# A change to a kernel

A Trainium2 kernel in raw Bass. Each change is traced through the code before it is run; then its result is given, and at the end why.

## The kernel

This version passes the check below. Parts that the changes do not touch are left out, as marked.

~~~python
from contextlib import ExitStack
import concourse.bass as bass
from concourse import mybir
F32 = mybir.dt.float32
BF16 = mybir.dt.bfloat16
I32 = mybir.dt.int32
U32 = mybir.dt.uint32
ALU = mybir.AluOpType
ACT = mybir.ActivationFunctionType
AX_X = mybir.AxisListType.X
P = 128
GROUPS = 2
NB = P // GROUPS
QUAD = 4
NQ = NB // QUAD
SPQ = 8
# ... lines 17 to 27 stand in the diff
        ps_agg = bank[0:2]
# ... lines 29 to 69 stand in the diff
        s_const = sem("s_const")
        s_prep = sem("s_prep")
        s_prepe = sem("s_prepe")
        s_bn = sem("s_bn")
        s_st = sem("s_st")
        s_pc = sem("s_pc")
        s_xs = sem("s_xs")
        s_m1 = sem("s_m1")
        s_ae = sem("s_ae")
        s_rn = sem("s_rn")
        s_th = sem("s_th")
        s_ht = sem("s_ht")
        s_x1 = sem("s_x1")
        s_b2 = sem("s_b2")
        s_v2 = sem("s_v2")
        s_pr = sem("s_pr")
        s_r2 = sem("s_r2")
        s_keep = sem("s_keep")
        s_xt = sem("s_xt")
        s_xe = sem("s_xe")
        s_lg = sem("s_lg")
        s_l1 = sem("s_l1")
        s_l2 = sem("s_l2")
# ... lines 93 to 105 stand in the diff
            body(first)
            if last - first > 1:
                with eng.Fori(first + 1, last) as J:
                    body(J)
        @block.sync
        def _(sp):
            for dst, src in ((eW_sb[:, :], eW), (Wx_sb[:, :], Wx), (Wh_sb[:, :], Wh),
                             (gw_sb[:, :], gate_w), (bcol[:, :], b.rearrange("(u o) -> u o", o=1)),
                             (gb_bc[:, :], gate_b.rearrange("(o e) -> o e", o=1).broadcast_to([P, NE]))):
                sp.dma_start(dst, src).then_inc(s_w, 16)
            def quad(J, u, Q):
                if not (isinstance(Q, int) and Q < UN):
                    sp.wait_ge(s_m1, Q - UN + 1)
                xv = xq[:, u, :].rearrange("p (b d) -> p b d", b=QUAD)
                av = aq[:, u, :].rearrange("p (b d) -> p b d", b=QUAD)
                sp.dma_start(xv, x_bt[:, bass.ds(QUAD * Q, QUAD), :]).then_inc(s_ld[u], 16)
                sp.dma_start(av, a_bt[:, bass.ds(QUAD * Q, QUAD), :]).then_inc(s_ld[u], 16)
            def tiles(u, TQ, g, q):
                if not (isinstance(TQ, int) and TQ < UN):
                    sp.wait_ge(s_x1, TQ - UN + 1)
                for tp in range(2):
                    dst = x2r[tp * NB:(tp + 1) * NB, u, :].rearrange("p (i d) -> p i d", i=QUAD)
                    sp.dma_start(dst, x_tb[tp, g, :, bass.ds(QUAD * q, QUAD), :]).then_inc(s_x2[u], 16)
            def b1(J):
# ... lines 130 to 143 stand in the diff
            g = nc.gpsimd
            g.memset(ident[:, :], 0.0).then_inc(s_pc, 1)
            g.memset(mhalf[:, :], -0.5)
            g.memset(eps_ln[:, :], LN_EPS)
            pool.wait_ge(s_pc, 1)
            g.affine_select(out=ident[:, :], in_=ident[:, :], compare_op=ALU.not_equal, fill=1.0, base=0,
# ... lines 150 to 157 stand in the diff
                g.tensor_scalar(sc[:, 0, :], nrm[:, h, :], GNN_EPS, None, ALU.max).then_inc(s_pc, 1)
                pool.wait_ge(s_pc, c + 1)
                g.tensor_tensor(sc[:, 2, :], sc[:, 0, :], sc[:, 1, :], ALU.mult).then_inc(s_pc, 1)
                pool.wait_ge(s_pc, c + 2)
                g.tensor_tensor(sc[:, 3, :], sc[:, 0, :], sc[:, 2, :], ALU.mult).then_inc(s_pc, 1)
                pool.wait_ge(s_pc, c + 3)
                g.tensor_tensor(sc[:, 4, :], sc[:, 3, :], mhalf[:, :], ALU.pow).then_inc(s_pc, 1)
                pool.wait_ge(s_pc, c + 4)
                if not (isinstance(Q, int) and Q < 2):
                    pool.wait_ge(s_m1, Q - 1)
                g.tensor_tensor(xs[:, h, :].rearrange("p (b d) -> p b d", b=QUAD),
                                xq[:, u, :].rearrange("p (b d) -> p b d", b=QUAD),
                                sc[:, 4, :].rearrange("p (b o) -> p b o", o=1).broadcast_to([P, QUAD, P]),
# ... lines 171 to 177 stand in the diff
                g.tensor_tensor(ve2[:, h, :], mvs[:, h, :, 1], eps_ln[:, :], ALU.add).then_inc(s_pr, 1)
                pool.wait_ge(s_pr, TQ + 1)
                g.tensor_tensor(rs2[:, bass.ds(QUAD * TQ, QUAD)], ve2[:, h, :], mhalf[:, :],
                                ALU.pow).then_inc(s_r2, 1)
                pool.wait_ge(s_ix, TQ + 1)
                g.tensor_copy(top_v[:, bass.ds(QUAD * TQ, QUAD), :], mx8[:, h, :, 0:2])
                g.tensor_copy(top_i[:, bass.ds(QUAD * TQ, QUAD), :], ix8[:, h, :, 0:2]).then_inc(s_kt, 1)
            def b1(J):
                for u in range(UN):
                    scale(u, UN * J + u)
            loop(pool, 0, NQ // UN, b1)
            def b2(J):
                for u in range(UN):
                    if not (isinstance(J, int) and J == 0 and u == 0):
                        keep((u + 1) % 2, UN * J + u - 1)
                    scale(u, NQ + UN * J + u)
# ... lines 194 to 200 left out
        def _(pe):
            mm = nc.tensor.matmul
            pe.wait_ge(s_w, 16 * 6)
            pe.wait_ge(s_const, 1)
            mm(bank[7][:, 0:P], eW_sb[:, :], center[:, :], start=True, stop=True).then_inc(s_prep, 1)
            pe.wait_ge(s_prepe, 1)
            mm(bank[7][:, P:2 * P], eWcT[:, :], Wx_sb[:, :], start=True, stop=True)
            mm(bank[7][:, 2 * P:2 * P + NE], center[:, :], gw_sb[:, :], start=True, stop=True).then_inc(s_prep, 1)
            pe.wait_ge(s_prepe, 2)
            def agg(u, Q, j):
                if j == 0:
                    pe.wait_ge(s_xs, Q + 1)
                    if not (isinstance(Q, int) and Q < 2):
                        pe.wait_ge(s_ae, Q - 1)
# ... lines 215 to 240 left out
            def steps(RQ, fresh, h_tile, TQ, agg_u, aggQ):
# ... lines 242 to 244 left out
                i = mm(bankr[:, :], Ec[:, :], AX[:, bass.ds(SPQ * RQ, SPQ), :], start=True, stop=True,
                       skip_group_check=True)
                if fresh:
                    i.then_inc(s_rn, 1)
                for k in range(SPQ):
                    S = SPQ * RQ + k
                    if not (fresh and k == 0):
                        pe.wait_ge(s_th, S)
                        prev = HT[:, (u_of[0] + (0 if k else 1)) % 2, ((k - 1) % SPQ) * NB:((k - 1) % SPQ + 1) * NB]
                        mm(bankr[:, k * NB:(k + 1) * NB], Wh_sb[:, :], prev, start=False, stop=True,
                           skip_group_check=True).then_inc(s_rn, 1)
# ... lines 256 to 265 left out
            def b1(J):
# ... lines 267 to 270 left out
            pe.wait_ge(s_ae, NQ)
            def b2(J):
# ... lines 273 to 280 left out
            pe.wait_ge(s_ae, 2 * NQ)
# ... lines 282 to 291 left out
        def _(act):
            a = nc.scalar.activation
            act.wait_ge(s_prep, 1)
            nc.scalar.copy(eWcT[:, :], bank[7][:, 0:P]).then_inc(s_prepe, 1)
            act.wait_ge(s_prep, 2)
            nc.scalar.copy(Ec[:, :], bank[7][:, P:2 * P])
            nc.scalar.copy(gwc[:, :], bank[7][:, 2 * P:2 * P + NE]).then_inc(s_prepe, 1)
            def agg_out(u, Q, g, q):
                act.wait_ge(s_m1, Q + 1)
                nc.scalar.copy(AX[:, g * P:(g + 1) * P, bass.ds(QUAD * q, QUAD)],
                               ps_agg[u % 2][:, :].rearrange("p (b t) -> p t b", b=QUAD)).then_inc(s_ae, 1)
            def x1T_out(h, TQ):
# ... lines 304 to 306 left out
                nc.scalar.copy(x1T[:, h, :], ps_xt[:, :]).then_inc(s_xe, 1)
            def steps(u, RQ, TQ, aggu, aggQ, aggq):
                for k in range(SPQ):
# ... lines 310 to 313 left out
                    a(HT[:, u % 2, k * NB:(k + 1) * NB], ps_rnn[u % 2][:, k * NB:(k + 1) * NB], ACT.Tanh,
                      bias=bcol[:, :]).then_inc(s_th, 1)
# ... lines 316 to 319 left out
            def b1(J):
# ... lines 321 to 323 left out
            def b2(J):
# ... lines 325 to 336 left out
        def _(dve):
            v = nc.vector
            def stats(u, Q):
                n = Q + 1
                h = u % 2
                dve.wait_ge(s_ld[u], (Q - u) * 8 + 32)
                if not (isinstance(Q, int) and Q < 2):
                    dve.wait_ge(s_xs, Q - 1)
# ... lines 345 to 352 left out
            def tile_a(u, h, TQ):
# ... lines 354 to 358 left out
                v.tensor_tensor(x1s[:, h, :], ps_ht[:, :], x2r[:, u, :], ALU.add).then_inc(s_x1, 1)
# ... lines 360 to 370 left out
            def tile_c(u, h, TQ):
                dve.wait_ge(s_lg, TQ + 1)
                dve.wait_ge(s_r2, TQ + 1)
                v.tensor_tensor(lgs[:, h, :, :], ps_lg[:, 0:QUAD * NE].rearrange("p (i e) -> p i e", i=QUAD),
                                rs2[:, bass.ds(QUAD * TQ, QUAD)].rearrange("p (i o) -> p i o", o=1)
                                .broadcast_to([P, QUAD, NE]), ALU.mult).then_inc(s_l1, 1)
                dve.wait_ge(s_l1, TQ + 1)
                v.tensor_tensor(lgs[:, h, :, :], lgs[:, h, :, :],
                                gb_bc[:, :].rearrange("p (o e) -> p o e", o=1).broadcast_to([P, QUAD, NE]),
                                ALU.add).then_inc(s_l2, 1)
# ... lines 381 to 390 left out
            def b1(J):
# ... lines 392 to 395 left out
            def b2(J):
                for u in range(UN):
# ... lines 398 to 402 left out
                    stats(u, NQ + UN * J + u)
                    if not start:
                        tile_c(*t)
            loop(dve, 0, NQ // UN, b2)
            def b3(J):
                for u in range(UN):
                    t = (u - 1) % UN, (u + 1) % 2, NQ + UN * J + u - 1
                    tile_a(*t)
                    tile_b(*t)
                    tile_c(*t)
            loop(dve, 0, NQ // UN, b3)
            t = UN - 1, 1, 2 * NQ - 1
            tile_a(*t)
# ... lines 416 to 574 stand in the diff
    import numpy as _np
    import concourse.bacc as _bacc
    from concourse import mybir as _mybir
    from concourse.bass_utils import run_bass_kernel_spmd as _run
    nc = _bacc.Bacc("TRN2", target_bir_lowering=False, num_devices=1)
    arrays, args = {}, []
    for name in _INS:
        a = _np.ascontiguousarray(inputs[name])
        arrays[f"in_{name}_dram"] = a
        args.append(nc.dram_tensor(f"in_{name}_dram", a.shape, _mybir.dt.from_np(a.dtype), kind="ExternalInput").ap())
    args.append(nc.dram_tensor("out_0_dram", inputs['x'].shape, F32, kind="ExternalOutput").ap())
    build(nc, *args)
    r = _run(nc, [arrays], core_ids=[0])
    return r.results[0]["out_0_dram"]
~~~

## The check

Each version is built for the chip and then run in the instruction-level simulator with its race detector on. The run must end, and the outputs must be finite and agree with the reference within bounds. A version can fail by a data race, a semaphore race, a deadlock, NaN or inf, wrong values, a read of memory that it has not written, or a refusal by the build. The simulator fills memory that was never written with NaN and refuses most reads of bytes that still belong to an earlier tile.

## Change 1, to the kernel above

~~~diff
--- before.py
+++ after.py
@@ -17,11 +17,21 @@
 UN = 4
 GNN_EPS = 1e-7
 LN_EPS = 1e-5
+C_RSTD, C_NMR, C_W1, C_W2, C_POS2, C_TOKEN = range(P, P + 6)
+W_A = P + 6
+W_B = W_A + P
+NOWHERE = 1 << 16
 def build(nc, x, adj, eW, Wx, Wh, b, gate_w, gate_b, w1, b1, w2, b2, gamma, beta, out):
     NE, _, F = w1.shape
+    NBLK = P + NE
+    NQUAD = NBLK // QUAD
+    NIT = NBLK + 8
     with ExitStack() as ctx:
         def sb(name, shape, dt=F32):
             return ctx.enter_context(nc.sbuf_tensor(name, shape, dt))
+        front = ExitStack()
+        def fsb(name, shape, dt=F32):
+            return front.enter_context(nc.sbuf_tensor(name, shape, dt))
         def sem(name):
             return ctx.enter_context(nc.semaphore(name))
         bank = [ctx.enter_context(nc.psum_tensor(f"bank{i}", [P, 512], F32)) for i in range(8)]
@@ -29,41 +39,42 @@
         ps_rnn = bank[2:4]
         ps_ht, ps_xt, ps_lg = bank[4], bank[5], bank[6]
         ident = sb("ident", [P, P])
-        center = sb("center", [P, P])
-        eW_sb = sb("eW_sb", [P, P])
-        Wx_sb = sb("Wx_sb", [P, P])
-        Wh_sb = sb("Wh_sb", [P, P])
-        bcol = sb("bcol", [P, 1])
-        gw_sb = sb("gw_sb", [P, NE])
-        gb_bc = sb("gb_bc", [P, NE])
-        eWcT = sb("eWcT", [P, P])
-        Ec = sb("Ec", [P, P])
-        gwc = sb("gwc", [P, NE])
         mhalf = sb("mhalf", [P, QUAD])
         eps_ln = sb("eps_ln", [P, QUAD])
-        xq = sb("xq", [P, UN, QUAD * P])
-        aq = sb("aq", [P, UN, QUAD * P])
-        xs = sb("xs", [P, 2, QUAD * P])
-        AX = sb("AX", [P, GROUPS * P, NB])
-        HT = sb("HT", [P, 2, QUAD * P])
-        x2r = sb("x2r", [P, UN, QUAD * P])
-        x1s = sb("x1s", [P, 2, QUAD * P])
-        x1T = sb("x1T", [P, 2, QUAD * P])
-        R0 = sb("R0", [P, P, P])
-        bnb = sb("bnb", [P, 2, QUAD, 6])
-        mv = sb("mv", [P, 2, QUAD, 2])
-        nrm = sb("nrm", [P, 2, QUAD])
-        sc = sb("sc", [P, 5, QUAD])
-        bnb2 = sb("bnb2", [P, 2, QUAD, 6])
+        rows = sb("rows", [P, P, W_A])
         mv2 = sb("mv2", [P, P, 2])
         rs2 = sb("rs2", [P, P])
-        ve2 = sb("ve2", [P, 2, QUAD])
-        lgs = sb("lgs", [P, 2, QUAD, NE])
-        mvs = sb("mvs", [P, 2, QUAD, 2])
-        mx8 = sb("mx8", [P, 2, QUAD, 8])
-        ix8 = sb("ix8", [P, 2, QUAD, 8], U32)
         top_v = sb("top_v", [P, P, 2])
         top_i = sb("top_i", [P, P, 2])
+        filler = sb("filler", [P, W_B])
+        center = fsb("center", [P, P])
+        eW_sb = fsb("eW_sb", [P, P])
+        Wx_sb = fsb("Wx_sb", [P, P])
+        Wh_sb = fsb("Wh_sb", [P, P])
+        bcol = fsb("bcol", [P, 1])
+        gw_sb = fsb("gw_sb", [P, NE])
+        gb_bc = fsb("gb_bc", [P, NE])
+        eWcT = fsb("eWcT", [P, P])
+        Ec = fsb("Ec", [P, P])
+        gwc = fsb("gwc", [P, NE])
+        xq = fsb("xq", [P, UN, QUAD * P])
+        aq = fsb("aq", [P, UN, QUAD * P])
+        xs = fsb("xs", [P, 2, QUAD * P])
+        AX = fsb("AX", [P, GROUPS * P, NB])
+        HT = fsb("HT", [P, 2, QUAD * P])
+        x2r = fsb("x2r", [P, UN, QUAD * P])
+        x1s = fsb("x1s", [P, 2, QUAD * P])
+        x1T = fsb("x1T", [P, 2, QUAD * P])
+        bnb = fsb("bnb", [P, 2, QUAD, 6])
+        mv = fsb("mv", [P, 2, QUAD, 2])
+        nrm = fsb("nrm", [P, 2, QUAD])
+        sc = fsb("sc", [P, 5, QUAD])
+        bnb2 = fsb("bnb2", [P, 2, QUAD, 6])
+        ve2 = fsb("ve2", [P, 2, QUAD])
+        lgs = fsb("lgs", [P, 2, QUAD, NE])
+        mvs = fsb("mvs", [P, 2, QUAD, 2])
+        mx8 = fsb("mx8", [P, 2, QUAD, 8])
+        ix8 = fsb("ix8", [P, 2, QUAD, 8], U32)
         s_ld = [sem(f"s_ld{i}") for i in range(UN)]
         s_x2 = [sem(f"s_x2{i}") for i in range(UN)]
         s_w = sem("s_w")
@@ -93,13 +104,17 @@
         s_mx = sem("s_mx")
         s_ix = sem("s_ix")
         s_kt = sem("s_kt")
+        s_fill = sem("s_fill")
+        s_fv = sem("s_fv")
+        dram_a = nc.dram_tensor("rows_by_first", [NBLK * P, W_A], F32)
+        dram_b = nc.dram_tensor("rows_by_second", [NBLK * P, W_B], F32)
         x_bt = x.rearrange("b l d -> l b d")
         a_bt = adj.rearrange("b l m -> l b m")
         x_tb = x.rearrange("(g b) (i two) d -> two g b i d", g=GROUPS, two=2)
         o_tb = out.rearrange("(g b) (i two) d -> two g b i d", g=GROUPS, two=2)
-        front = ExitStack()
         block = front.enter_context(nc.Block())
         def hold(eng, semaphore, value):
+            value = value if isinstance(value, int) else eng.to_reg(value)
             eng.wait_ge(s_const, 1)
             eng.wait_ge(semaphore, value)
         def loop(eng, first, last, body):
@@ -130,14 +145,24 @@
                 for u in range(UN):
                     quad(J, u, UN * J + u)
             loop(sp, 0, NQ // UN, b1)
+            def fill(J):
+                n = NBLK // 8
+                for dram, w in ((dram_a, W_A), (dram_b, W_B)):
+                    sp.dma_start(dram.ap().rearrange("(i p) w -> p i w", p=P)[:, bass.ds(n * J, n), :],
+                                 filler[:, 0:w].rearrange("p (o w) -> p o w", o=1).broadcast_to([P, n, w])
+                                 ).then_inc(s_fill, 16)
             def b2(J):
                 for u in range(UN):
                     quad(J, u, NQ + UN * J + u)
                     tiles(u, UN * J + u, 0, UN * J + u)
+                if isinstance(J, int):
+                    sp.wait_ge(s_fv, 1)
+                fill(J)
             loop(sp, 0, NQ // UN, b2)
             def b3(J):
                 for u in range(UN):
                     tiles(u, NQ + UN * J + u, 1, UN * J + u)
+                fill(J + 4)
             loop(sp, 0, NQ // UN, b3)
         @block.gpsimd
         def _(pool):
@@ -150,8 +175,12 @@
                             pattern=[[-1, P]], channel_multiplier=1).then_inc(s_pc, 1)
             pool.wait_ge(s_pc, 2)
             g.tensor_scalar(center[:, :], ident[:, :], -1.0 / P, None, ALU.add).then_inc(s_const, 1)
+            g.memset(filler[:, :], 0.0).then_inc(s_pc, 1)
+            pool.wait_ge(s_pc, 3)
+            g.iota(filler[:, C_POS2:C_TOKEN + 1].bitcast(I32), [[0, 2]], base=NOWHERE,
+                   channel_multiplier=1).then_inc(s_fv, 1)
             def scale(u, Q):
-                c = 2 + 4 * Q
+                c = 3 + 4 * Q
                 pool.wait_ge(s_st, Q + 1)
                 h = u % 2
                 g.tensor_tensor(sc[:, 1, :], mv[:, h, :, 1], eps_ln[:, :], ALU.add)
@@ -171,7 +200,7 @@
                                 ALU.mult).then_inc(s_xs, 1)
             def keep(h, TQ):
                 pool.wait_ge(s_x1, TQ + 1)
-                g.tensor_copy(R0[:, bass.ds(QUAD * TQ, QUAD), :],
+                g.tensor_copy(rows[:, bass.ds(QUAD * TQ, QUAD), 0:P],
                               x1s[:, h, :].rearrange("p (i d) -> p i d", i=QUAD)).then_inc(s_keep, 1)
                 pool.wait_ge(s_v2, TQ + 1)
                 g.tensor_copy(mv2[:, bass.ds(QUAD * TQ, QUAD), :], mvs[:, h, :, :])
@@ -416,159 +445,431 @@
             tile_b(*t)
             tile_c(*t)
         front.close()
-        W1 = AX[:, 80:144, :].rearrange("p a b -> p (a b)").rearrange("p (e f) -> p e f", e=NE)
-        W2 = AX[:, 144:208, :].rearrange("p a b -> p (a b)").rearrange("p (e c f) -> p e c f", e=NE, c=2)
-        b1c = sb("b1c", [P, NE, 2])
-        b2r = sb("b2r", [1, NE * P])
-        ones = sb("ones", [1, P])
+        W1b = sb("W1b", [P, NE, F + 2])
+        W2 = sb("W2", [P, NE, 2, P])
+        b2k = sb("b2k", [P, P])
+        b2hi = sb("b2hi", [P, P], BF16)
+        b2mid = sb("b2mid", [P, P], BF16)
+        b2lo = sb("b2lo", [P, P], BF16)
+        b2s = sb("b2s", [P, P], BF16)
+        sel = sb("sel", [P, NE, P], BF16)
         gm_bc = sb("gm_bc", [P, P])
         bt_bc = sb("bt_bc", [P, P])
-        Gt = AX[:, 0:32, :].rearrange("p a b -> p (a b)").rearrange("p (t e) -> p t e", e=NE)
-        Gu = AX[:, 32:64, :].rearrange("p a b -> p (a b)").rearrange("p (t e) -> p t e", e=NE)
-        ixf = AX[:, 64:80, :].rearrange("p a b -> p (a b)").rearrange("p (t e) -> p t e", e=8)
+        ones = sb("ones", [P, P], BF16)
+        neg_tri = sb("neg_tri", [P, P], BF16)
+        iota_e = sb("iota_e", [P, NE])
+        iota_i = sb("iota_i", [P, NIT])
+        tok = sb("tok", [P, P], I32)
+        tokf = sb("tokf", [P, P], I32)
         e2 = sb("e2", [P, P])
         w_1 = sb("w_1", [P, P])
-        w_2 = sb("w_2", [P, P])
-        zs = sb("zs", [P, 512])
-        zT = sb("zT", [P, 512])
-        acc = sb("acc", [P, 512])
-        hs = sb("hs", [P, 2, 512])
-        nmr = sb("nmr", [P, P])
+        M = sb("M", [P, NE, P], BF16)
+        zeros = sb("zeros", [P, 512])
+        cum = sb("cum", [P, NE, P])
+        cend = sb("cend", [P, NE])
+        cnt = sb("cnt", [P, NE])
+        cnti = sb("cnti", [P, NE], I32)
+        nbi = sb("nbi", [P, NE], I32)
+        nb = sb("nb", [P, NE])
+        iend = sb("iend", [P, NE])
+        off = sb("off", [P, NE])
+        posf = sb("posf", [P, P])
+        pos1 = sb("pos1", [P, P], I32)
+        cmp = sb("cmp", [1, NIT, NE - 1])
+        etf = sb("etf", [1, NIT])
+        et_act = sb("et_act", [1, 2, NIT], I32)
+        et_pe = sb("et_pe", [1, 2, NIT], I32)
+        R = sb("R", [P, UN, QUAD, W_B])
+        zq = sb("zq", [P, 2, QUAD * P])
+        xT = sb("xT", [P, 2, QUAD * P])
+        wr = sb("wr", [P, 2, QUAD, F + 2])
+        hs = sb("hs", [P, QUAD, 2 * P])
         fst = sb("fst", [P, QUAD, 6])
         fmv = sb("fmv", [P, QUAD, 2])
+        fve = sb("fve", [P, QUAD])
+        fsd = sb("fsd", [P, QUAD])
         frs = sb("frs", [P, QUAD])
-        iota_e = sb("iota_e", [P, NE])
-        d = {k: sem("d_" + k) for k in ("w", "c", "v", "e", "z", "zt", "ze", "h", "hr", "o", "acc", "b", "r", "out", "p")}
+        r_w, r_c, r_v, r_e, r_M, r_ps, r_b, r_pool = (sem("r_" + k) for k in ("w", "c", "v", "e", "M", "ps", "b", "pool"))
+        r_b2 = sem("r_b2")
+        ready = sem("ready")
+        scat_a = sem("scat_a")
+        e_ld = [sem(f"e_ld{i}") for i in range(UN)]
+        e_sc = [sem(f"e_sc{i}") for i in range(UN)]
+        e_z, e_zt, e_xe, e_wc, e_h, e_r0, e_r1, e_o, e_acc, e_bn, e_ag, e_ve, e_sd, e_f1, e_f2, e_fin, e_rs = (
+            sem("e_" + k) for k in ("z", "zt", "xe", "wc", "h", "r0", "r1", "o", "acc", "bn", "ag", "ve", "sd", "f1",
+                                    "f2", "fin", "rs"))
+        out_rows = out.rearrange("b l d -> (b l) d")
+        qa = dram_a.ap().rearrange("(q j p) w -> p q j w", p=P, j=QUAD)
+        qb = dram_b.ap().rearrange("(q j p) w -> p q j w", p=P, j=QUAD)
+        ps_z, ps_h, ps_o = bank[0:2], bank[2:6], bank[6:8]
+        scrap = sb("scrap", [P, 1])
+        limit = {}
+        def scatter(dst, idx, src, n):
+            return nc.gpsimd.indirect_dma_start(dst, bass.IndirectOffsetOnAxis(ap=idx, axis=0), src, None,
+                                                bounds_check=limit[n], oob_is_err=False)
         with nc.Block() as block:
+            def passes(eng, body):
+                for r in range(2):
+                    n = NQUAD // UN
+                    for u in range(UN):
+                        body(r, u, u + NQUAD * r, u, False)
+                    with eng.Fori(1, n - 1) as J:
+                        for u in range(UN):
+                            body(r, UN * J + u, UN * J + u + NQUAD * r, u, False)
+                    for u in range(UN):
+                        q = NQUAD - UN + u
+                        body(r, q, q + NQUAD * r, u, u == UN - 1)
             @block.sync
             def _(sp):
-                sp.dma_start(W1, w1.rearrange("e h f -> h e f")).then_inc(d["w"], 16)
-                sp.dma_start(W2, w2.rearrange("e (c f) h -> f e c h", c=2)).then_inc(d["w"], 16)
+                for k in range(3):
+                    sp.dma_start(b2k[k * NE:(k + 1) * NE, :], b2).then_inc(r_b2, 16)
                 for c in range(2):
-                    sp.dma_start(b1c[:, :, c], b1.rearrange("e (c f) -> c f e", c=2)[c], allow_slow_non_contiguous=True).then_inc(d["w"], 16)
-                sp.dma_start(b2r[:, :], b2.rearrange("(o e) h -> o (e h)", o=1)).then_inc(d["w"], 16)
-                sp.dma_start(gm_bc[:, :], gamma.rearrange("(o e) -> o e", o=1).broadcast_to([P, P])).then_inc(d["w"], 16)
-                sp.dma_start(bt_bc[:, :], beta.rearrange("(o e) -> o e", o=1).broadcast_to([P, P])).then_inc(d["w"], 16)
-                for g in range(2):
-                    with sp.Fori(0, NQ) as q:
-                        TQ = q + NQ * g
-                        sp.wait_ge(d["b"], 4 * TQ + 4)
-                        for tp in range(2):
-                            sp.dma_start(o_tb[tp, g, :, bass.ds(QUAD * q, QUAD), :],
-                                         acc[tp * NB:(tp + 1) * NB, :].rearrange("p (i d) -> p i d", i=QUAD)).then_inc(d["out"], 16)
-                sp.wait_ge(d["out"], 32 * 32)
+                    sp.dma_start(W1b[:, :, F + c], b1.rearrange("e (c f) -> c f e", c=2)[c],
+                                 allow_slow_non_contiguous=True).then_inc(r_w, 16)
+                sp.dma_start(W1b[:, :, 0:F], w1.rearrange("e h f -> h e f")).then_inc(r_w, 16)
+                sp.dma_start(W2[:, :, :, :], w2.rearrange("e (c f) h -> f e c h", c=2)).then_inc(r_w, 16)
+                for dst, src in ((gm_bc, gamma), (bt_bc, beta)):
+                    sp.dma_start(dst[:, :], src.rearrange("(o e) -> o e", o=1).broadcast_to([P, P])).then_inc(r_w, 16)
+                def quad(r, q, G, u, last):
+                    if isinstance(q, int) and q == 0:
+                        sp.wait_ge(scat_a, 16 * P)
+                    if not (isinstance(G, int) and G < UN):
+                        sp.wait_ge(e_sc[u], 16 * (G - u))
+                    if r == 0:
+                        sp.dma_start(R[:, u, :, 0:W_A], qa[:, bass.ds(q, 1), :, :].rearrange("p o j w -> p (o j) w")
+                                     ).then_inc(e_ld[u], 16)
+                    else:
+                        sp.dma_start(R[:, u, :, :], qb[:, bass.ds(q, 1), :, :].rearrange("p o j w -> p (o j) w")
+                                     ).then_inc(e_ld[u], 16)
+                for r in range(2):
+                    if r == 0:
+                        for u in range(UN):
+                            quad(r, u, u, u, False)
+                    else:
+                        for u in range(UN):
+                            sp.wait_ge(e_sc[u], 16 * NQUAD)
+                    with sp.Fori(1 - r, NQUAD // UN) as J:
+                        for u in range(UN):
+                            quad(r, UN * J + u, UN * J + u + NQUAD * r, u, False)
+                for u in range(UN):
+                    sp.wait_ge(e_sc[u], 16 * 2 * NQUAD)
             @block.gpsimd
             def _(pool):
-                nc.gpsimd.memset(ones[:, :], 1.0)
-                nc.gpsimd.iota(iota_e[:, :], [[1, NE]], base=0, channel_multiplier=0, allow_small_or_imprecise_dtypes=True).then_inc(d["c"], 1)
-                with pool.Fori(0, 32) as TQ:
-                    pool.wait_ge(d["r"], TQ + 1)
-                    nc.gpsimd.tensor_tensor(frs[:, :], frs[:, :], mhalf[:, :], ALU.pow).then_inc(d["p"], 1)
+                g = nc.gpsimd
+                g.memset(ones[:, :], 1.0).then_inc(r_pool, 1)
+                g.memset(neg_tri[:, :], -1.0).then_inc(r_pool, 1)
+                g.memset(zeros[:, :], 0.0)
+                pool.wait_ge(r_pool, 2)
+                g.affine_select(out=neg_tri[:, :], in_=neg_tri[:, :], compare_op=ALU.is_ge, fill=0.0, base=0,
+                                pattern=[[-1, P]], channel_multiplier=1)
+                g.iota(iota_e[:, :], [[1, NE]], base=0, channel_multiplier=0, allow_small_or_imprecise_dtypes=True)
+                g.iota(iota_i[:, :], [[1, NIT]], base=-1, channel_multiplier=0,
+                       allow_small_or_imprecise_dtypes=True).then_inc(r_pool, 1)
+                pool.wait_ge(r_pool, 3)
+                for tp in range(2):
+                    g.iota(tok[tp * NB:(tp + 1) * NB, :].rearrange("p (g i) -> p g i", g=GROUPS),
+                           [[NB * P, GROUPS], [2, NB]], base=tp, channel_multiplier=P).then_inc(r_pool, 1)
+                    pool.wait_ge(r_pool, 4 + tp)
+                g.memset(sel[:, :, :], 0.0).then_inc(r_c, 1)
+                pool.wait_ge(r_c, 1)
+                g.tensor_copy(rows[:, :, C_TOKEN].bitcast(I32), tok[:, :]).then_inc(r_pool, 1)
+                for k in range(3):
+                    g.affine_select(out=sel[:, :, :], in_=sel[:, :, :], compare_op=ALU.not_equal, fill=1.0,
+                                    base=-NE * k, pattern=[[-1, NE], [0, P]],
+                                    channel_multiplier=1).then_inc(r_pool, 1)
+                    pool.wait_ge(r_pool, 7 + k)
+                for n in (NBLK * P, P * P):
+                    limit[n] = pool.to_reg(n - 1)
+                pool.wait_ge(ready, 1)
+                pool.wait_ge(s_fill, 16 * 16)
+                for t in range(P):
+                    scatter(dram_a.ap(), pos1[:, t:t + 1], rows[:, t, :], NBLK * P).then_inc(scat_a, 16)
+                def quad(r, q, G, u, last):
+                    for j in range(QUAD):
+                        if r == 0:
+                            hold(pool, e_acc, QUAD * G + j + 1)
+                            scatter(dram_b.ap(), R[:, u, j, C_POS2:C_POS2 + 1].bitcast(I32), R[:, u, j, :],
+                                    NBLK * P).then_inc(e_sc[u], 16)
+                        else:
+                            if j == 0:
+                                hold(pool, e_fin, G - NQUAD + 1)
+                            scatter(out_rows, R[:, u, j, C_TOKEN:C_TOKEN + 1].bitcast(I32), R[:, u, j, W_A:W_B],
+                                    P * P).then_inc(e_sc[u], 16)
+                passes(pool, quad)
             @block.tensor
             def _(pe):
                 mm = nc.tensor.matmul
-                pe.wait_ge(d["w"], 16 * 7)
-                pe.wait_ge(d["c"], 1)
-                with pe.Fori(0, 32) as TQ:
-                    pe.wait_ge(d["z"], TQ + 1)
-                    for j in range(QUAD):
-                        i = nc.tensor.transpose(ps_ht[:, j * P:(j + 1) * P], zs[:, j * P:(j + 1) * P], ident[:, :])
-                    i.then_inc(d["zt"], 1)
-                    pe.wait_ge(d["ze"], TQ + 1)
-                    for e in range(NE):
-                        for c in range(2):
-                            mm(ps_rnn[c][:, :], W1[:, e, c * P:(c + 1) * P], zT[:, :], start=True, stop=True).then_inc(d["h"], 1)
-                        pe.wait_ge(d["hr"], 2 * NE * TQ + 2 * e + 2)
-                        for j in range(QUAD):
-                            o = ps_agg[0][:, j * P:(j + 1) * P]
-                            mm(o, hs[:, 0, j * P:(j + 1) * P], W2[:, e, 0, :], start=True, stop=False)
-                            mm(o, hs[:, 1, j * P:(j + 1) * P], W2[:, e, 1, :], start=False, stop=False)
-                            i = mm(o, ones[:, :], b2r[:, e * P:(e + 1) * P], start=False, stop=True)
-                        i.then_inc(d["o"], 1)
-                        pe.wait_ge(d["acc"], NE * TQ + e + 1)
+                pe.wait_ge(r_c, 1)
+                for r in range(2):
+                    pe.wait_ge(r_M, r + 1)
+                    if r == 1:
+                        pe.wait_ge(r_b, 1)
+                    for c in range(4):
+                        mm(bank[c][:, :], ones[:, :], M[:, 4 * c:4 * c + 4, :].rearrange("p e t -> p (e t)"),
+                           start=True, stop=True)
+                        mm(bank[4 + c][:, :], neg_tri[:, :], M[:, 4 * c:4 * c + 4, :].rearrange("p e t -> p (e t)"),
+                           start=True, stop=True).then_inc(r_ps, 1)
+                pe.wait_ge(ready, 1)
+                pe.wait_ge(r_w, 16 * 6)
+                pe.wait_ge(r_v, 1)
+                def turn(G, u):
+                    pe.wait_ge(e_z, G + 1)
+                    if not (isinstance(G, int) and G < 2):
+                        pe.wait_ge(e_xe, G - 1)
+                    for j in range(QUAD):
+                        i = nc.tensor.transpose(ps_z[u % 2][:, j * P:(j + 1) * P], zq[:, u % 2, j * P:(j + 1) * P],
+                                                ident[:, :])
+                    i.then_inc(e_zt, 1)
+                def first(G, u, j):
+                    it = QUAD * G + j
+                    if j == 0:
+                        pe.wait_ge(e_xe, G + 1)
+                    pe.wait_ge(e_wc, it + 1)
+                    if not (isinstance(G, int) and G < 1):
+                        pe.wait_ge(e_r0, it - 3)
+                        pe.wait_ge(e_r1, it - 3)
+                    for c in range(2):
+                        i = mm(ps_h[j][:, c * P:(c + 1) * P], wr[:, u % 2, j, c * P:(c + 1) * P],
+                               xT[:, u % 2, j * P:(j + 1) * P], start=True, stop=True)
+                    i.then_inc(e_h, 1)
+                def second(G, u, j, e):
+                    it = QUAD * G + j
+                    if j == 0 and not (isinstance(G, int) and G < 2):
+                        pe.wait_ge(e_acc, it - 4)
+                    pe.wait_ge(e_r0, it + 1)
+                    pe.wait_ge(e_r1, it + 1)
+                    o = ps_o[u % 2][:, j * P:(j + 1) * P]
+                    mm(o, sel[:, bass.ds(e, 1), :].rearrange("p o m -> p (o m)"), b2s[:, :], start=True, stop=False,
+                       skip_group_check=True)
+                    for c in range(2):
+                        i = mm(o, hs[:, j, c * P:(c + 1) * P],
+                               W2[:, bass.ds(e, 1), c, :].rearrange("p o f -> p (o f)"), start=False, stop=c == 1,
+                               skip_group_check=True)
+                    i.then_inc(e_o, 1)
+                def quad(r, q, G, u, last):
+                    e = [pe.value_load(et_pe[0:1, r, bass.ds(QUAD * q + j, 1)], min_val=0, max_val=NE - 1)
+                         for j in range(QUAD)]
+                    start = isinstance(q, int) and q == 0
+                    if start:
+                        turn(G, u)
+                    for j in range(QUAD):
+                        first(G, u, j)
+                        if j == 2 and not last:
+                            turn(G + 1, (u + 1) % UN)
+                        if j:
+                            second(G, u, j - 1, e[j])
+                        elif not start:
+                            second(G - 1, (u - 1) % UN, QUAD - 1, e[0])
+                    if last:
+                        second(G, u, QUAD - 1, pe.value_load(et_pe[0:1, r, QUAD * q + QUAD:QUAD * q + QUAD + 1],
+                                                            min_val=0, max_val=NE - 1))
+                passes(pe, quad)
             @block.scalar
             def _(act):
-                act.wait_ge(d["w"], 16 * 7)
-                act.wait_ge(d["v"], 1)
-                nc.scalar.activation(e2[:, :], e2[:, :], ACT.Exp).then_inc(d["e"], 1)
-                with act.Fori(0, 32) as TQ:
-                    act.wait_ge(d["zt"], TQ + 1)
-                    nc.scalar.copy(zT[:, :], ps_ht[:, :]).then_inc(d["ze"], 1)
-                    for e in range(NE):
-                        for c in range(2):
-                            act.wait_ge(d["h"], 2 * NE * TQ + 2 * e + c + 1)
-                            nc.scalar.activation(hs[:, c, :], ps_rnn[c][:, :], ACT.Relu, bias=b1c[:, e, c:c + 1]).then_inc(d["hr"], 1)
+                a = nc.scalar.activation
+                act.wait_ge(r_v, 1)
+                a(e2[:, :], e2[:, :], ACT.Exp).then_inc(r_e, 1)
+                act.wait_ge(ready, 1)
+                act.wait_ge(r_w, 16 * 6)
+                def turn_out(G, u):
+                    act.wait_ge(e_zt, G + 1)
+                    nc.scalar.copy(xT[:, u % 2, :], ps_z[u % 2][:, :]).then_inc(e_xe, 1)
+                def weights(G, u, j, e):
+                    if not (isinstance(G, int) and G < 2):
+                        act.wait_ge(e_h, QUAD * (G - 2) + j + 1)
+                        act.wait_ge(e_r0, QUAD * (G - 2) + j + 1)
+                    nc.scalar.copy(wr[:, u % 2, j, :], W1b[:, bass.ds(e, 1), :].rearrange("p o f -> p (o f)")
+                                   ).then_inc(e_wc, 1)
+                def relu(G, u, j):
+                    it = QUAD * G + j
+                    act.wait_ge(e_h, it + 1)
+                    if not (isinstance(G, int) and G < 1):
+                        act.wait_ge(e_o, it - 3)
+                    a(hs[:, j, P:2 * P], ps_h[j][:, P:2 * P], ACT.Relu, bias=wr[:, u % 2, j, F + 1:F + 2]
+                      ).then_inc(e_r1, 1)
+                def root(G):
+                    n = G - NQUAD
+                    act.wait_ge(e_ve, n + 1)
+                    if not (isinstance(n, int) and n < 1):
+                        act.wait_ge(e_rs, n)
+                    a(fsd[:, :], fve[:, :], ACT.Sqrt).then_inc(e_sd, 1)
+                def experts(r, q):
+                    return [act.value_load(et_act[0:1, r, bass.ds(QUAD * q + j, 1)], min_val=0, max_val=NE - 1)
+                            for j in range(QUAD)]
+                def quad(r, q, G, u, last):
+                    start = isinstance(q, int) and q == 0
+                    if start:
+                        for j, e in enumerate(experts(r, q)):
+                            weights(G, u, j, e)
+                        turn_out(G, u)
+                    e = None if last else experts(r, q + 1)
+                    for j in range(QUAD):
+                        relu(G, u, j)
+                        if not last:
+                            weights(G + 1, (u + 1) % UN, j, e[j])
+                        if j == 2 and not last:
+                            turn_out(G + 1, (u + 1) % UN)
+                        if j == 1 and r == 1 and not start:
+                            root(G - 1)
+                    if last and r == 1:
+                        root(G)
+                passes(act, quad)
             @block.vector
             def _(dve):
                 v = nc.vector
+                chain = sem("r_chain")
                 n = [0]
-                s_c = sem("d_chain")
-                s_f = sem("d_final")
                 def link(i):
                     n[0] += 1
-                    i.then_inc(s_c, 1)
-                    dve.wait_ge(s_c, n[0])
-                dve.wait_ge(d["w"], 16 * 7)
-                dve.wait_ge(d["c"], 1)
-                v.tensor_tensor(e2[:, :], top_v[:, :, 1], top_v[:, :, 0], ALU.subtract).then_inc(d["v"], 1)
-                dve.wait_ge(d["e"], 1)
+                    i.then_inc(chain, 1)
+                    dve.wait_ge(chain, n[0])
+                def bct(t, k=NE):
+                    return t.rearrange("p (o t) -> p o t", o=1).broadcast_to([P, k, P])
+                def bce(t):
+                    return t.rearrange("p (e o) -> p e o", o=1).broadcast_to([P, NE, P])
+                v.tensor_tensor(e2[:, :], top_v[:, :, 1], top_v[:, :, 0], ALU.subtract).then_inc(r_v, 1)
+                dve.wait_ge(r_b2, 16 * 3)
+                dve.wait_ge(r_c, 1)
+                B = 3 * NE
+                link(v.memset(b2s[:, :], 0.0))
+                link(v.tensor_copy(b2hi[0:B, :], b2k[0:B, :]))
+                link(v.tensor_tensor(b2k[0:B, :], b2k[0:B, :], b2hi[0:B, :], ALU.subtract))
+                link(v.tensor_copy(b2mid[0:B, :], b2k[0:B, :]))
+                link(v.tensor_tensor(b2k[0:B, :], b2k[0:B, :], b2mid[0:B, :], ALU.subtract))
+                link(v.tensor_copy(b2lo[0:B, :], b2k[0:B, :]))
+                link(v.tensor_copy(b2s[0:B, :], b2lo[0:B, :]))
+                link(v.tensor_copy(b2s[0:2 * NE, :], b2mid[0:2 * NE, :]))
+                link(v.tensor_copy(b2s[0:NE, :], b2hi[0:NE, :]))
+                for r in range(2):
+                    link(v.tensor_tensor(M[:, :, :], bce(iota_e[:, :]), bct(top_i[:, :, r]), ALU.is_equal))
+                    v.memset(posf[:, 0:1], 0.0).then_inc(r_M, 1)
+                    for c in range(4):
+                        dve.wait_ge(r_ps, 4 * r + c + 1)
+                        link(v.tensor_tensor_scan(cum[:, 4 * c:4 * c + 4, :].rearrange("p e t -> p (e t)"),
+                                                  bank[c][:, :], zeros[:, :],
+                                                  0.0 if c == 0 else cum[:, 4 * c - 1, P - 1:P], ALU.add, ALU.add))
+                    link(v.tensor_copy(cend[:, :], cum[:, :, P - 1]))
+                    link(v.tensor_copy(cnt[:, 0:1], cend[:, 0:1]))
+                    link(v.tensor_tensor(cnt[:, 1:NE], cend[:, 1:NE], cend[:, 0:NE - 1], ALU.subtract))
+                    link(v.tensor_scalar(cnti[:, :], cnt[:, :], float(P - 1), None, ALU.add))
+                    link(v.tensor_scalar(nbi[:, :], cnti[:, :], 7, None, ALU.arith_shift_right))
+                    link(v.tensor_copy(nb[:, :], nbi[:, :]))
+                    link(v.tensor_tensor_scan(iend[:, :], nb[:, :], zeros[:, 0:NE], 0.0, ALU.add, ALU.add))
+                    link(v.tensor_tensor(off[:, :], iend[:, :], nb[:, :], ALU.subtract))
+                    link(v.tensor_scalar(off[:, :], off[:, :], float(P), None, ALU.mult))
+                    link(v.tensor_tensor(off[:, :], off[:, :], cend[:, :], ALU.subtract))
+                    link(v.tensor_tensor(off[:, :], off[:, :], cnt[:, :], ALU.add))
+                    for e in range(NE):
+                        i = v.scalar_tensor_tensor(out=cum[:, e, :], in0=cum[:, e, :], scalar=off[:, e:e + 1],
+                                                   in1=bank[4 + e // 4][:, (e % 4) * P:(e % 4 + 1) * P],
+                                                   op0=ALU.add, op1=ALU.add)
+                    n[0] += 1
+                    i.then_inc(chain, 1)
+                    if r == 0:
+                        v.memset(posf[:, 0:1], 0.0).then_inc(r_b, 1)
+                    dve.wait_ge(chain, n[0])
+                    link(v.tensor_tensor(cum[:, :, :], cum[:, :, :], M[:, :, :], ALU.mult))
+                    link(v.tensor_reduce(posf[:, :], cum[:, :, :].rearrange("p e t -> p t e"), AX_X, ALU.add))
+                    dst = pos1[:, :] if r == 0 else rows[:, :, C_POS2].bitcast(I32)
+                    link(v.tensor_copy(dst, posf[:, :]))
+                    link(v.tensor_tensor(cmp[:, :, :],
+                                         iota_i[0:1, :].rearrange("p (i o) -> p i o", o=1)
+                                         .broadcast_to([1, NIT, NE - 1]),
+                                         iend[0:1, 0:NE - 1].rearrange("p (o e) -> p o e", o=1)
+                                         .broadcast_to([1, NIT, NE - 1]), ALU.is_ge))
+                    link(v.tensor_reduce(etf[:, :], cmp[:, :, :], AX_X, ALU.add))
+                    link(v.tensor_copy(et_pe[:, r, :], etf[:, :]))
+                    link(v.tensor_copy(et_act[:, r, 0:NIT - 1], etf[:, 1:NIT]))
+                dve.wait_ge(r_e, 1)
                 link(v.tensor_scalar(w_1[:, :], e2[:, :], 1.0, None, ALU.add))
                 link(v.reciprocal(w_1[:, :], w_1[:, :]))
-                link(v.tensor_tensor(w_2[:, :], w_1[:, :], e2[:, :], ALU.mult))
-                def bc(t):
-                    return t.rearrange("p (t o) -> p t o", o=1).broadcast_to([P, P, NE])
-                io = iota_e[:, :].rearrange("p (o e) -> p o e", o=1).broadcast_to([P, P, NE])
-                link(v.tensor_tensor(Gt, io, top_i[:, :, 0:1].broadcast_to([P, P, NE]), ALU.is_equal))
-                link(v.tensor_tensor(Gt, Gt, bc(w_1[:, :]), ALU.mult))
-                link(v.tensor_tensor(Gu, io, top_i[:, :, 1:2].broadcast_to([P, P, NE]), ALU.is_equal))
-                link(v.tensor_tensor(Gu, Gu, bc(w_2[:, :]), ALU.mult))
-                link(v.tensor_tensor(Gt, Gt, Gu, ALU.add))
-                link(v.tensor_tensor(nmr[:, :], mv2[:, :, 0], rs2[:, :], ALU.mult))
-                link(v.tensor_scalar(nmr[:, :], nmr[:, :], -1.0, None, ALU.mult))
-                with dve.Fori(0, 32) as TQ:
-                    if True:
-                        for j in range(QUAD):
-                            T = QUAD * TQ + j
-                            i = v.tensor_scalar(zs[:, j * P:(j + 1) * P], R0[:, T, :], rs2[:, bass.ds(T, 1)], nmr[:, bass.ds(T, 1)], ALU.mult, ALU.add)
-                        i.then_inc(d["z"], 1)
-                        dve.wait_ge(d["z"], TQ + 1)
-                        dve.wait_ge(d["out"], 32 * TQ)
-                        v.tensor_copy(acc[:, :], zs[:, :]).then_inc(d["b"], 1)
-                        dve.wait_ge(d["b"], 4 * TQ + 1)
-                        for e in range(NE):
-                            dve.wait_ge(d["o"], NE * TQ + e + 1)
-                            if e:
-                                dve.wait_ge(d["acc"], NE * TQ + e)
-                            for j in range(QUAD):
-                                T = QUAD * TQ + j
-                                a = acc[:, j * P:(j + 1) * P]
-                                i = v.scalar_tensor_tensor(out=a, in0=ps_agg[0][:, j * P:(j + 1) * P], scalar=Gt[:, T, e:e + 1],
-                                                           in1=a, op0=ALU.mult, op1=ALU.add)
-                            i.then_inc(d["acc"], 1)
-                        dve.wait_ge(d["acc"], NE * TQ + NE)
-                        for j in range(QUAD):
-                            i = v.bn_stats(fst[:, j, :], acc[:, j * P:(j + 1) * P])
-                        i.then_inc(d["b"], 1)
-                        hold(dve, d["b"], 4 * TQ + 2)
-                        for j in range(QUAD):
-                            i = v.bn_aggr(fmv[:, j, :], fst[:, j, :])
-                        i.then_inc(d["b"], 1)
-                        dve.wait_ge(d["b"], 4 * TQ + 3)
-                        v.tensor_scalar(frs[:, :], fmv[:, :, 1], LN_EPS, None, ALU.add).then_inc(d["r"], 1)
-                        dve.wait_ge(d["p"], TQ + 1)
-                        for j in range(QUAD):
-                            a = acc[:, j * P:(j + 1) * P]
-                            i = v.tensor_scalar(a, a, fmv[:, j, 0:1], frs[:, j:j + 1], ALU.subtract, ALU.mult)
-                        i.then_inc(s_f, 1)
-                        dve.wait_ge(s_f, 3 * TQ + 1)
-                        a4 = acc[:, :].rearrange("p (j d) -> p j d", j=QUAD)
-                        def bd(t):
-                            return t[:, :].rearrange("p (o d) -> p o d", o=1).broadcast_to([P, QUAD, P])
-                        v.tensor_tensor(a4, a4, bd(gm_bc), ALU.mult).then_inc(s_f, 1)
-                        dve.wait_ge(s_f, 3 * TQ + 2)
-                        v.tensor_tensor(a4, a4, bd(bt_bc), ALU.add).then_inc(s_f, 1)
-                        dve.wait_ge(s_f, 3 * TQ + 3)
-                        v.tensor_tensor(a4, a4, R0[:, bass.ds(QUAD * TQ, QUAD), :], ALU.add).then_inc(d["b"], 1)
+                link(v.tensor_tensor(rows[:, :, C_W2], w_1[:, :], e2[:, :], ALU.mult))
+                link(v.tensor_copy(rows[:, :, C_W1], w_1[:, :]))
+                link(v.tensor_copy(rows[:, :, C_RSTD], rs2[:, :]))
+                link(v.tensor_tensor(e2[:, :], mv2[:, :, 0], rs2[:, :], ALU.mult))
+                link(v.tensor_scalar(rows[:, :, C_NMR], e2[:, :], -1.0, None, ALU.mult))
+                dve.wait_ge(r_pool, 9)
+                dve.wait_ge(r_w, 16 * 6)
+                v.memset(posf[:, 0:1], 0.0).then_inc(ready, 1)
+                def zed(r, G, u):
+                    dve.wait_ge(e_ld[u], 4 * (G - u) + 16)
+                    if not (isinstance(G, int) and G < 2):
+                        dve.wait_ge(e_zt, G - 1)
+                    for j in range(QUAD):
+                        i = v.tensor_scalar(zq[:, u % 2, j * P:(j + 1) * P], R[:, u, j, 0:P],
+                                            R[:, u, j, C_RSTD:C_RSTD + 1], R[:, u, j, C_NMR:C_NMR + 1],
+                                            ALU.mult, ALU.add)
+                    i.then_inc(e_z, 1)
+                def relu(G, u, j):
+                    it = QUAD * G + j
+                    dve.wait_ge(e_h, it + 1)
+                    if not (isinstance(G, int) and G < 1):
+                        dve.wait_ge(e_o, it - 3)
+                    v.tensor_scalar(hs[:, j, 0:P], ps_h[j][:, 0:P], wr[:, u % 2, j, F:F + 1], 0.0, ALU.add,
+                                    ALU.max).then_inc(e_r0, 1)
+                def share(r, G, u, j):
+                    it = QUAD * G + j
+                    dve.wait_ge(e_o, it + 1)
+                    w = C_W2 if r else C_W1
+                    y = R[:, u, j, W_A:W_B]
+                    v.scalar_tensor_tensor(out=y, in0=ps_o[u % 2][:, j * P:(j + 1) * P], scalar=R[:, u, j, w:w + 1],
+                                           in1=y if r else zq[:, u % 2, j * P:(j + 1) * P], op0=ALU.mult,
+                                           op1=ALU.add).then_inc(e_acc, 1)
+                def norm_a(G, u):
+                    m = G - NQUAD
+                    hold(dve, e_acc, QUAD * G + QUAD)
+                    for j in range(QUAD):
+                        i = v.bn_stats(fst[:, j, :], R[:, u, j, W_A:W_B])
+                    i.then_inc(e_bn, 1)
+                    hold(dve, e_bn, m + 1)
+                    v.memset(scrap[:, :], 0.0)
+                    for j in range(QUAD):
+                        i = v.bn_aggr(fmv[:, j, :], fst[:, j, :])
+                    i.then_inc(e_ag, 1)
+                    dve.wait_ge(e_ag, m + 1)
+                    v.tensor_scalar(fve[:, :], fmv[:, :, 1], LN_EPS, None, ALU.add).then_inc(e_ve, 1)
+                def norm_b(G, u):
+                    m = G - NQUAD
+                    for j in range(QUAD):
+                        y = R[:, u, j, W_A:W_B]
+                        i = v.scalar_tensor_tensor(out=y, in0=y, scalar=fmv[:, j, 0:1], in1=gm_bc[:, :],
+                                                   op0=ALU.subtract, op1=ALU.mult)
+                    i.then_inc(e_f1, 1)
+                    dve.wait_ge(e_sd, m + 1)
+                    v.reciprocal(frs[:, :], fsd[:, :]).then_inc(e_rs, 1)
+                    dve.wait_ge(e_rs, m + 1)
+                    dve.wait_ge(e_f1, m + 1)
+                    for j in range(QUAD):
+                        y = R[:, u, j, W_A:W_B]
+                        i = v.scalar_tensor_tensor(out=y, in0=y, scalar=frs[:, j:j + 1], in1=R[:, u, j, 0:P],
+                                                   op0=ALU.mult, op1=ALU.add)
+                    i.then_inc(e_f2, 1)
+                    dve.wait_ge(e_f2, m + 1)
+                    y = R[:, u, :, W_A:W_B]
+                    v.tensor_tensor(y, y, bt_bc[:, :].rearrange("p (o d) -> p o d", o=1).broadcast_to([P, QUAD, P]),
+                                    ALU.add).then_inc(e_fin, 1)
+                def quad(r, q, G, u, last):
+                    start = isinstance(q, int) and q == 0
+                    if start:
+                        zed(r, G, u)
+                    for j in range(QUAD):
+                        relu(G, u, j)
+                        if j:
+                            share(r, G, u, j - 1)
+                        elif not start:
+                            share(r, G - 1, (u - 1) % UN, QUAD - 1)
+                            if r:
+                                norm_a(G - 1, (u - 1) % UN)
+                        if j == 0 and not last:
+                            zed(r, G + 1, (u + 1) % UN)
+                        if j == 2 and r and not start:
+                            norm_b(G - 1, (u - 1) % UN)
+                    if last:
+                        share(r, G, u, QUAD - 1)
+                        if r:
+                            norm_a(G, u)
+                            norm_b(G, u)
+                passes(dve, quad)
 _INS = ['x', 'adj', 'L0_gnn_e_weight', 'L0_gnn_Wx', 'L0_gnn_Wh', 'L0_gnn_b', 'L0_ffn_gate_w', 'L0_ffn_gate_b',
         'L0_ffn_w1', 'L0_ffn_b1', 'L0_ffn_w2', 'L0_ffn_b2', 'L0_ffn_gamma', 'L0_ffn_beta']
 def kernel(**inputs):
~~~

### Trace

1. Hunks in order.
- New constants: `W_A` = 134, `W_B` = 262, `NOWHERE`, `NBLK`, `NQUAD`, `NIT`; `front` and `fsb` created early.
- Front-only tiles move to `fsb`; `R0` becomes `rows` [128,128,134]; `filler` added.
- `s_fill`, `s_fv`, DRAM scratch `dram_a`, `dram_b`; `hold` gains `to_reg`.
- SP: `fill` in `b2` and `b3`.
- Pool: `filler` memset and iota; `c = 3 + 4 * Q`.
- `keep` writes `rows[..., 0:P]`.
- Second block rewritten: routing (`M`, `cum`, banks 0-7), scatters, two passes over ring `R`, `ps_z` = banks 0-1, `ps_h` = banks 2-5, `ps_o` = banks 6-7.

2. Sizes. The old `W1` view is 64×64 = 4096 elements over NE experts with two halves of 128, so F = 256 and NE = 16. NBLK = 144, NQUAD = 36, NIT = 152, NQ = 16.

3. Space per partition. Persistent tiles: `rows` 68608 B, the rest about 5.2 KiB, roughly 72 KiB. Front: `AX` 64 KiB, three 8 KiB rings, four 4 KiB tiles, constants about 4 KiB, roughly 108 KiB. The sum of 180 KiB lies well under 208. Second block: `W1b` 16512, `W2` 16384, `R` 16768, `cmp` 9120, `wr` 8256, `cum` 8192, `sel`, `M`, `zq`, `xT`, `hs` 4096 each, the rest about 12 KiB, roughly 105 KiB. It fits once `front.close()` frees the front.

4. Fill counts. `b2` runs J = 0..3 and `b3` runs J+4 = 4..7, n = 18, so 8×18 = 144 blocks are covered. Two DMAs each give 16×16 = 256, equal to `pool.wait_ge(s_fill, 16 * 16)`. The wait on `s_fv` at J = 0 precedes every fill. On `s_pc`: ident memset 1, affine_select 2, filler memset 3, so `c = 3 + 4 * Q` agrees; the wait for 3 orders memset before iota.

5. Routing, PE against DVE. With r = 0, `r_ps` reaches 1..4, and each scan waits for `4 * r + c + 1`. The increment sits on the `bank[4 + c]` matmul, and the Trainium skill, page "TensorE: Matmul & The Clock Gate", states that matmuls complete in program order, so `bank[c]` is complete. `r_M` is incremented by a memset issued after the `link` wait on the `M` write. For r = 1 the rewrite of `M` follows the wait `r_ps >= 4`.

6. Is `bank[4..7]` free when PE overwrites it at r = 1? PE waits `r_M >= 2` first; that memset follows `dve.wait_ge(chain, n[0])` on the last `scalar_tensor_tensor` of r = 0, so the reads are done.

7. Same-engine write over write on `posf`. At r = 0: `v.memset(posf[:, 0:1], 0.0).then_inc(r_M, 1)` is followed by many linked instructions. Then `v.memset(posf[:, 0:1], 0.0).then_inc(r_b, 1)` is issued before `dve.wait_ge(chain, n[0])`, which covers only the earlier instruction. The next `link` (the `cum × M` product) waits on an instruction issued after the memset, on a strict FIFO queue, before `tensor_reduce` writes `posf`. That leaves an intervening completed instruction; the suspicion is weak.

8. Pool neighbours in the second block. `r_pool`: memsets 1, 2; `iota_i` 3; `tok` 4, 5; the `C_TOKEN` copy 6; the `sel` selects 7, 8, 9; DVE waits for 9 before `ready`. `r_c` is incremented by the `sel` memset, after the wait for 5, so `neg_tri`, `zeros` and `iota_e`, issued before the instruction giving 3, precede it. The `sel` chain waits after each select. Counts agree.

9. SP loads. r = 0: G = 0 waits `scat_a >= 2048`, matching 128 scatters. G = 4, u = 0 waits `e_sc[0] >= 64`, four scatters of G = 0; only after that reload can G = 4's scatters add. r = 1 waits `e_sc[u] >= 576` = 9×64 for all u, so all `dram_b` scatters have landed. G = 36, u = 0 waits 576; the final wait is 1152 = 18×64. DVE `e_ld[u] >= 4*(G-u)+16`: G = 4 gives 32, G = 71, u = 3 gives 288 = 18×16. Correct. Columns 134..261 of `R` are written by `share` at r = 0 before the scatter, guarded by `e_acc`.

10. Expert indices. ACT reads `et_act` up to index 4×35+3 = 143, within the written 0..150; PE reads up to 144. `iota_i` starts at -1, so `et_pe[i]` is the expert of block i-1 and `et_act[i]` that of block i, as `second(G, u, j - 1, e[j])` needs.

11. `zq` ring. `zed(G+1)` writes slot (u+1)%2, last read by the transposes of G-1 (`e_zt >= G`) and by `share(G-1, j=3)`, the DVE instruction directly before at r = 0. That write-after-read on one engine has no semaphore: `share` increments `e_acc`, and DVE does not wait on it in pass 0. A possible race report.

12. `ps_h[j]` and its two readers. PE writes columns 0..255 of bank 2+j and increments `e_h`. Then ACT runs `act.wait_ge(e_h, it + 1)` and reads `ps_h[j][:, P:2 * P]`; DVE runs `dve.wait_ge(e_h, it + 1)` and reads `ps_h[j][:, 0:P]`. Is either ordered against the other? At G = 0, j = 0 each waits only on `e_h >= 1`; the `e_o` wait is skipped, and later it concerns `it - 3` alike for both. ACT waits on `e_r0` only in `weights`, for quad G-2 of that call; DVE never waits on `e_r1`. Both read all 128 partitions of bank 2, released by the same increment. The Trainium skill, page "PSUM — Partial Sum Buffer", states that two engines on one bank and quadrant collide, ScalarE read against VectorE read included and at disjoint columns too, with wrong data. The old code had ACT alone on `ps_rnn[c]`. Nothing orders this pair, at it = 0 and at all 288 blocks.

13. `ps_o`. `second(G, u, j)` writes columns j×128 of bank 6 + u%2 after waiting `e_acc` only at j = 0. DVE `share(G, u, 0)` reads bank 6 after `e_o >= 1`, while PE `second(0, 0, 1)` writes bank 6 after `e_r0, e_r1 >= 2`. DVE order is relu(1), then share(0), so `e_r0 >= 2` releases PE just as share(0) starts reading. A TensorE write and a VectorE read meet in one bank with no wait between them: a second bank conflict.

14. Remaining rings. `ps_z` reuse waits `e_xe >= G-1`; `wr` reuse waits `e_h` and `e_r0`, with ACT's own bias read two quads earlier; `hs` reuse waits `e_o >= it-3`. `root(G-1)` at ACT j = 1 needs `e_ve` from `norm_a` at DVE j = 0, which needs `e_o` of block 4G-1, issued by PE after `first(G, 0)`, whose weights were copied in the previous quad: no cycle. On the legality of the converting `cnti` write and the register count, the Trainium skill does not say.

15. Weighing. Counts and space close. First met and unordered on every schedule is the ACT/DVE pair on bank 2 (step 12), then the PE/DVE pair on bank 6 (step 13); step 11 is only possible. The forecast is a data race by PSUM bank conflict.

Verdict before the run: it fails with a data race (chance of passing: 24 in 100).

### Result

The version failed with a data race.

~~~text
PsumBankConflict: PSUM bank conflict (core 0): Activation READ(bank2) and the earlier DVE READ(bank2) both use PSUM bank 2, partitions 0-31, and nothing orders them: the earlier instruction is DVE instruction #1000 and engine Activation is only synchronized with DVE instructions through #999.
Prior Instruction I-10894 : DVE TensorScalarPtr wait:S[e_h]>=1 out=[dt.float32@hs_set:[[1024, 128], [1, 128]]] in=[dt.float32@bank2_set:[[512, 128], [1, 128]], dt.float32@wr_set+256:[[2064, 128], [1, 1]], 0] op0=AluOpType.add reverse0=False op1=AluOpType.max reverse1=False apply_transpose=False is_tensor_scalar_addr=False is_scalar_tensor_tensor=False is_tensor_tensor_scan=False negate_second_output=False  update:S[e_r0]++1
Current Instruction I-8356 : ACT Activation wait:S[e_h]>=1 out=[dt.float32@hs_set+128:[[1024, 128], [1, 128]]] in=[dt.float32@bank2_set+128:[[512, 128], [1, 128]], dt.float32@wr_set+257:[[2064, 128], [1, 1]], 1, 0] func=ActivationFunctionType.Relu  update:S[e_r1]++1
~~~

## Trying a fix

Step 12 names this fault. Activation I-8356 and DVE instruction #1000 (I-10894) both wait only for e_h>=1 and read bank2, so nothing orders them. ACT must also wait for e_r0. Step 13's slip on ps_o is mended too, by alternating its banks per block and counting e_acc.

~~~diff
--- before.py
+++ after.py
@@ -635,9 +635,9 @@
                 def second(G, u, j, e):
                     it = QUAD * G + j
-                    if j == 0 and not (isinstance(G, int) and G < 2):
-                        pe.wait_ge(e_acc, it - 4)
+                    if not (isinstance(G, int) and G < 1 and j < 2):
+                        pe.wait_ge(e_acc, it - 1)
                     pe.wait_ge(e_r0, it + 1)
                     pe.wait_ge(e_r1, it + 1)
-                    o = ps_o[u % 2][:, j * P:(j + 1) * P]
+                    o = ps_o[j % 2][:, j * P:(j + 1) * P]
                     mm(o, sel[:, bass.ds(e, 1), :].rearrange("p o m -> p (o m)"), b2s[:, :], start=True, stop=False,
                        skip_group_check=True)
@@ -686,4 +686,5 @@
                     if not (isinstance(G, int) and G < 1):
                         act.wait_ge(e_o, it - 3)
+                    act.wait_ge(e_r0, it + 1)
                     a(hs[:, j, P:2 * P], ps_h[j][:, P:2 * P], ACT.Relu, bias=wr[:, u % 2, j, F + 1:F + 2]
                       ).then_inc(e_r1, 1)
@@ -813,5 +814,5 @@
                     w = C_W2 if r else C_W1
                     y = R[:, u, j, W_A:W_B]
-                    v.scalar_tensor_tensor(out=y, in0=ps_o[u % 2][:, j * P:(j + 1) * P], scalar=R[:, u, j, w:w + 1],
+                    v.scalar_tensor_tensor(out=y, in0=ps_o[j % 2][:, j * P:(j + 1) * P], scalar=R[:, u, j, w:w + 1],
                                            in1=y if r else zq[:, u % 2, j * P:(j + 1) * P], op0=ALU.mult,
                                            op1=ALU.add).then_inc(e_acc, 1)
~~~

ACT now reads a ps_h bank only after DVE has finished with it. PE reuses an output bank two blocks later, once e_acc >= it - 1 shows that share of block it - 2 is done. DVE issues that share before the relu that PE also needs, so no wait cycle forms. No tile is added. The risks left are the unsynchronised zq write after read of step 11, register pressure and a fault beyond block 0 that the stop hid. Chance of passing: 77 in 100.

The patched version failed with a data race.

~~~text
RaceCondition: Single-core race (core 0)
WRITE(zq) without proper synchronization with prior op READ(zq) which is DVE instruction #1010, but this WRITE is only synchronized with DVE instructions through #1009.
Prior Instruction I-11067 : DVE TensorScalarPtr wait:S[e_o]>=3 out=[dt.float32@R_set+658:[[4192, 128], [1, 128]]] in=[dt.float32@bank6_set+256:[[512, 128], [1, 128]], dt.float32@R_set+654:[[4192, 128], [1, 1]], dt.float32@zq_set+256:[[1024, 128], [1, 128]]] op0=AluOpType.mult reverse0=False op1=AluOpType.add reverse1=False apply_transpose=False is_tensor_scalar_addr=False is_scalar_tensor_tensor=True is_tensor_tensor_scan=False negate_second_output=False  update:S[e_acc]++1
[cut]
~~~

### A second try, on top of the first

The first fault is gone; its patch held far enough for the zq race of step 11 to show. #1010 is share for G = 0, j = 2, since it waits e_o>=3 and reads zq_set+256. The text is cut before the writer; it is likely zed for G = 2, which rewrites slot 0. From relu at #1000, zed(1) takes #1001 to #1004, and relu(3) is #1009. The wait on e_o for block 3 leads through e_r0 only to #1009. The e_zt wait orders zed after the transposes, not after share, which change 1 made read zq. Before zed(G), DVE has issued every share through G - 2 and no later one, so zed must wait for e_acc >= QUAD * (G - 1). The patch belongs in zed, the one writer of zq.

~~~diff
--- before.py
+++ after.py
@@ -797,4 +797,5 @@
                     if not (isinstance(G, int) and G < 2):
                         dve.wait_ge(e_zt, G - 1)
+                        dve.wait_ge(e_acc, QUAD * (G - 1))
                     for j in range(QUAD):
                         i = v.tensor_scalar(zq[:, u % 2, j * P:(j + 1) * P], R[:, u, j, 0:P],
~~~

The wait covers the last share of quad G - 2, hence both unsynchronised reads of the slot. Those shares stand before zed in DVE's own order and need nothing from zed(G), so no deadlock follows. The count is 4 at G = 2 and 140 at G = 36. The tiles fst, fmv, frs, fve, hs and wr are already covered by e_ag, e_f1, e_f2, e_sd or e_o. The remaining risk is a later fault in pass 1 or the indirect scatters. Chance of passing: 80 in 100.

The patched version passed the check.

The run confirms that the patched version meets the check; it was not run on a chip. ACT's `relu` no longer overlaps DVE's on one block. No run tested the `ps_o` hunk alone, and no message named that pair. The second try's "no later one" fails at G = 36, where quad 35's shares are also issued. In pass 1 `norm_a` already waits for the same `e_acc` count from G = 38 on, so the `zed` wait adds nothing there.

## Why change 1 failed

By the Trainium skill, page "PSUM — Partial Sum Buffer", two engines may not access one bank and quadrant at once, two reads at disjoint columns included. In the original kernel ACT alone read `ps_rnn[c]`, and PE waited for `d["acc"]` before it rewrote `ps_agg[0]`. The same rule decides the `ps_o` pair. By that page a chip would raise `PSUM_COLLISION` and return wrong read data when the reads overlap (not run).

The second fault has another rule: the checker wants a tile's reads known complete before its rewrite, on the same engine too, and program order alone did not meet it. Only the race detector reported this one; no run shows a chip rewriting the slot before `share` had read it. Before the change DVE waited for `4 * TQ + 1` on `d["b"]` after `acc` had been copied from `zs`, so that read was covered before the next turn rewrote `zs`.

The trace in hindsight. Step 12 decided the first failure. Its statement that ACT waits on `e_r0` only in `weights` holds: that wait reaches back to earlier blocks and misses the current one. Step 11 found the second fault and step 15 ranked it "only possible"; the run after the first try reported it, at j = 2, while the step had named the share at j = 3 alone. The wait now in `zed` covers both. Step 13's pair was mended before any message could name it. The patched version was built and ran to its end, which settles step 14's doubts on `cnti` and registers for the build and the simulator, and bears out its finding of no cycle. Step 2 inferred NE = 16 and F = 256 from the old `W1` view, since the input shapes are not printed; the message's `wr` row of 2064 = 2×4×258 elements bears out F = 256.

To carry over. When a change splits the evacuation of a PSUM result between ScalarE and VectorE, or packs several results into one bank, list the bank and quadrant of every access and check that a wait orders each pair from two engines that share both, whether one increment releases them or two; disjoint columns do not separate two engines. When it gives a ring a further reader, check that some wait before the slot's rewrite covers that reader, on the same engine too for this checker, and add one where none does.
